# Regrouping of the units for the triangular inverses and a new rule for the step span of each group's inversion

A Trainium2 kernel in Tile, reviewed for correctness before it was run.

## The reference

~~~python
import numpy as np
import jax
import jax.numpy as jnp
def _softmax(x, axis=-1):
    return jax.nn.softmax(x, axis=axis)
def _gelu(x):
    return jax.nn.gelu(x, approximate=True)
def _silu(x):
    return jax.nn.silu(x)
def _sigmoid(x):
    return jax.nn.sigmoid(x)
def _layernorm(x, axis=-1, eps=1e-05):
    m = jnp.mean(x, axis=axis, keepdims=True)
    v = jnp.var(x, axis=axis, keepdims=True)
    return (x - m) / jnp.sqrt(v + eps)
def _scatter_add(tgt, idx, src, axis=0):
    return tgt.at[idx].add(src)
def _segment_sum(src, seg, n):
    return jax.ops.segment_sum(src, seg, n)
kernel_name = 'mk_sandwich_d1_jaxref_r2_46a774'
def setup_inputs(seed: int=0):
    np.random.seed(seed)
    _w = jnp.asarray
    def _L0_attn_setup():
        import jax, jax.numpy as jnp
        import numpy as np
        from jax import lax
        B, T, D, H = (4, 2048, 512, 16)
        d = D // H
        key = jax.random.key(seed)
        k0, k1, k2, k3, k4 = jax.random.split(key, 5)
        s = 1.0 / np.sqrt(D)
        x = jax.random.normal(k0, (B, T, D), dtype=jnp.float32)
        Wv = jax.random.normal(k1, (D, D), dtype=jnp.float32) * s
        Wo = jax.random.normal(k2, (D, D), dtype=jnp.float32) * s
        Wg = jax.random.normal(k3, (H, D), dtype=jnp.float32) * s
        Wb = jax.random.normal(k4, (H, D), dtype=jnp.float32) * s
        return {'x': x, 'Wv': Wv, 'Wo': Wo, 'Wg': Wg, 'Wb': Wb}
    _L0_attn_in = _L0_attn_setup()
    def _L0_ffn_setup():
        import jax, jax.numpy as jnp
        import numpy as np
        LN_EPS = 0.001
        EPS = 1e-05
        QB = 128.0
        def ste_round(x):
            return x + jax.lax.stop_gradient(jnp.round(x) - x)
        key = jax.random.key(seed)
        k1, k2 = jax.random.split(key)
        x = jax.random.normal(k1, (4, 4096, 512), dtype=jnp.float32)
        weight = jax.random.normal(k2, (512, 512), dtype=jnp.float32) * 0.02
        ln_gamma = jnp.ones((512,), dtype=jnp.float32)
        ln_beta = jnp.zeros((512,), dtype=jnp.float32)
        return {'x': x, 'weight': weight, 'ln_gamma': ln_gamma, 'ln_beta': ln_beta}
    _L0_ffn_in = _L0_ffn_setup()
    _d = {'L0_attn_x': _L0_attn_in['x'], 'L0_attn_Wv': _L0_attn_in['Wv'], 'L0_attn_Wo': _L0_attn_in['Wo'], 'L0_attn_Wg': _L0_attn_in['Wg'], 'L0_attn_Wb': _L0_attn_in['Wb'], 'L0_ffn_weight': _L0_ffn_in['weight'], 'L0_ffn_ln_gamma': _L0_ffn_in['ln_gamma'], 'L0_ffn_ln_beta': _L0_ffn_in['ln_beta']}
    _x0 = _d['L0_attn_x']
    _d['L0_attn_x'] = jax.random.normal(jax.random.fold_in(jax.random.key(seed), 1), (4, 4096, 512), dtype=_x0.dtype)
    del _x0
    return _d
def reference(L0_attn_x, L0_attn_Wv, L0_attn_Wo, L0_attn_Wg, L0_attn_Wb, L0_ffn_weight, L0_ffn_ln_gamma, L0_ffn_ln_beta):
    def _L0_attn_ref(x, Wv, Wo, Wg, Wb):
        import jax, jax.numpy as jnp
        import numpy as np
        from jax import lax
        B, T, D, H = (4, 2048, 512, 16)
        d = D // H
        Bb, Tt, Dd = x.shape
        dd = Dd // H
        rk = x.reshape(Bb, Tt, H, dd)
        rk = rk / jnp.maximum(jnp.linalg.norm(rk, axis=-1, keepdims=True), 1e-12)
        wk = jnp.pad(rk[:, :-1], ((0, 0), (1, 0), (0, 0), (0, 0)))
        v = (x @ Wv.T).reshape(Bb, Tt, H, dd)
        gate = jax.nn.sigmoid(x @ Wg.T)
        beta = jax.nn.sigmoid(x @ Wb.T)
        def step(S, inp):
            rk_t, wk_t, v_t, g_t, b_t = inp
            pred = jnp.einsum('bhk,bhkd->bhd', wk_t, S)
            err = (v_t - pred) * b_t[..., None]
            S = S + wk_t[..., None] * err[..., None, :]
            o = jnp.einsum('bhk,bhkd->bhd', rk_t, S) * g_t[..., None]
            return (S, o)
        to_time = lambda a: jnp.moveaxis(a, 1, 0)
        xs = (to_time(rk), to_time(wk), to_time(v), to_time(gate), to_time(beta))
        S0 = jnp.zeros((Bb, H, dd, dd), x.dtype)
        _, out = lax.scan(step, S0, xs)
        out = jnp.moveaxis(out, 0, 1).reshape(Bb, Tt, Dd)
        return out @ Wo.T
    def _L0_ffn_ref(x, weight, ln_gamma, ln_beta):
        import jax, jax.numpy as jnp
        import numpy as np
        LN_EPS = 0.001
        EPS = 1e-05
        QB = 128.0
        def ste_round(x):
            return x + jax.lax.stop_gradient(jnp.round(x) - x)
        mu = jnp.mean(x, axis=-1, keepdims=True)
        var = jnp.var(x, axis=-1, keepdims=True)
        xn = (x - mu) * jax.lax.rsqrt(var + LN_EPS) * ln_gamma + ln_beta
        beta = jnp.mean(jnp.abs(weight))
        w_q = jnp.clip(ste_round(weight / (beta + EPS)), -1.0, 1.0)
        gamma = jnp.max(jnp.abs(xn))
        xq = jnp.clip(xn * QB / gamma, -QB + EPS, QB - EPS)
        y = jnp.einsum('bsd,du->bsu', xq, w_q)
        return y * (gamma * beta / QB)
    x = L0_attn_x
    x = x + _layernorm(_L0_attn_ref(_layernorm(x, axis=-1), L0_attn_Wv, L0_attn_Wo, L0_attn_Wg, L0_attn_Wb), axis=-1)
    x = x + _layernorm(_L0_ffn_ref(_layernorm(x, axis=-1), L0_ffn_weight, L0_ffn_ln_gamma, L0_ffn_ln_beta), axis=-1)
    return x
_drawn_inputs = setup_inputs
def setup_inputs(seed=0):
    import zlib
    import numpy as np
    out = dict(_drawn_inputs(seed))
    spreads = {'L0_ffn_ln_gamma': (1.0, 0.2), 'L0_ffn_ln_beta': (0.0, 0.1)}
    factors = {}
    for name, (base, spread) in spreads.items():
        noise = np.random.default_rng([zlib.crc32(name.encode()), seed]).standard_normal(out[name].shape)
        drawn = base * np.exp(spread * noise) if base else spread * noise
        out[name] = jnp.asarray(drawn.astype(out[name].dtype))
    for name, factor in factors.items():
        out[name] = (out[name] * factor).astype(out[name].dtype)
    return out
~~~

## The kernel before

This version passed the check below.

~~~python
from contextlib import ExitStack
import concourse.bass as bass
import concourse.tile as tile
from concourse import bass_isa, mybir
from concourse.masks import make_identity
from concourse._compat import with_exitstack
F32 = mybir.dt.float32
AF = mybir.ActivationFunctionType
ALU = mybir.AluOpType
AX = mybir.AxisListType
P = 128
LN_EPS_OUTER = 1e-5
LN_EPS_FFN = 1e-3
EPS = 1e-5
QB = 128.0
ROUND = 12582912.0
@with_exitstack
def kernel_body(
    ctx: ExitStack,
    tc: tile.TileContext,
    x: bass.AP,
    wv: bass.AP,
    wo: bass.AP,
    wg: bass.AP,
    wb: bass.AP,
    wf: bass.AP,
    ln_g: bass.AP,
    ln_b: bass.AP,
    out: bass.AP,
):
    nc = tc.nc
    B, T, D = x.shape
    H = wg.shape[0]
    DH = D // H
    KC = D // P
    NU = T // DH
    HQ = P // DH
    NQ = H // HQ
    assert D == 512 and DH == 32 and HQ == B == 4 and T % (4 * DH) == 0
    const = ctx.enter_context(tc.tile_pool(name="const", bufs=1))
    dram = ctx.enter_context(tc.tile_pool(name="dram", bufs=1, space=bass.MemoryType.DRAM))
    psum = ctx.enter_context(tc.tile_pool(name="psum", bufs=4, space=bass.MemoryType.PSUM))
    x1_d = dram.tile([NU, P, D], F32, name="x1_d")
    xn_d = dram.tile([NU, P, D], F32, name="xn_d")
    h_d = dram.tile([NU, P, D], F32, name="h_d")
    v_d = dram.tile([NU, P, D], F32, name="v_d")
    def bank(name):
        return psum.tile([P, 512], F32, tag="bank", name=name)
    def quad(name):
        return psum.tile([P, 4, 512], F32, tag="quad", name=name, bufs=1)
    ident = const.tile([P, P], F32, name="ident")
    make_identity(nc, ident)
    mhalf = const.tile([P, H], F32, name="mhalf")
    nc.gpsimd.memset(mhalf, -0.5)
    gmax = const.tile([P, NU], F32, name="gmax")
    negm = const.tile([P, NU], F32, name="negm")
    lng = const.tile([P, KC], F32, name="lng")
    lnb = const.tile([P, KC], F32, name="lnb")
    wq = const.tile([P, KC, D], F32, name="wq")
    beta = const.tile([P, 1], F32, name="beta")
    eps2 = const.tile([P, 1], F32, name="eps2")
    def bcast(ap, shape, axis):
        return ap.unsqueeze(axis).to_broadcast(shape)
    def quarters(b):
        return slice(b * DH, (b + 1) * DH)
    def power(pool, t, name):
        r = pool.tile([P, 1], F32, tag="rstd", name=f"rstd_{name}")
        nc.gpsimd.tensor_tensor(r, t, mhalf[:, 0:1], ALU.pow)
        return r
    def rstd_of(pool, var, eps, name):
        t = pool.tile([P, 1], F32, tag="vpe", name=f"vpe_{name}")
        nc.gpsimd.tensor_scalar_add(t, var, eps)
        return power(pool, t, name)
    def mean_var(pool, src, name):
        st = pool.tile([P, 6], F32, tag="st", name=f"st_{name}")
        nc.vector.bn_stats(st, src)
        mv = pool.tile([P, 2], F32, tag="mv", name=f"mv_{name}")
        nc.vector.bn_aggr(mv, st)
        return mv
    with ExitStack() as ph1:
        once = ph1.enter_context(tc.tile_pool(name="once", bufs=1))
        mneg = once.tile([P, DH], F32, name="mneg")
        diag = once.tile([P, DH], F32, name="diag")
        nc.gpsimd.memset(mneg, -1.0)
        nc.gpsimd.memset(diag, 1.0)
        for b in range(B):
            s = quarters(b)
            nc.gpsimd.affine_select(
                out=mneg[s, :], in_=mneg[s, :], compare_op=ALU.is_gt, fill=0.0,
                base=0, pattern=[[1, DH]], channel_multiplier=-1,
            )
        S = once.tile([P, B, NQ, P], F32, name="state")
        NBD = 2
        tbds = []
        for i in range(NBD):
            tbds.append(once.tile([P, H, P], F32, name=f"tbd_{i}"))
        wvbT = once.tile([P, KC, D + 2 * H], F32, name="wvbT")
        woT = once.tile([P, KC, D], F32, name="woT")
        wk = ph1.enter_context(tc.tile_pool(name="wk", bufs=2))
        stat = ph1.enter_context(tc.tile_pool(name="stat", bufs=6))
        cx = [{} for _ in range(NU)]
        sizes = [4, 6, 6]
        NP = 4
        sizes += [2 * NP] * ((NU - sum(sizes)) // (2 * NP))
        firsts = [sum(sizes[:g]) for g in range(len(sizes))]
        assert sum(sizes) == NU
        pairs = {}
        by_seq = "p k (b t) -> p k b t"
        by_head = "p (h d) -> p h d"
        half = D // 2
        HH = H // 2
        def load(i):
            xt = wk.tile([P, D], F32, tag="x", name=f"x_{i}", bufs=4)
            cx[i]["x"] = xt
            for b in range(B):
                nc.sync.dma_start(out=xt[quarters(b), :], in_=x[b, i * DH : (i + 1) * DH, :])
        def x_stats(i):
            cx[i]["mv"] = mean_var(stat, cx[i]["x"], f"a{i}")
        def x_norm(i):
            my = cx[i]
            mv = my.pop("mv")
            rs = rstd_of(stat, mv[:, 1:2], LN_EPS_OUTER, f"a{i}")
            nc.gpsimd.tensor_scalar_mul(negm[:, i : i + 1], mv[:, 0:1], -1.0)
            nb = stat.tile([P, 1], F32, tag="nb", name=f"nb_a{i}")
            nc.gpsimd.tensor_tensor(nb, negm[:, i : i + 1], rs, ALU.mult)
            my["rs"], my["nb"] = rs, nb
        def keys(i):
            my = cx[i]
            my["h"] = wk.tile([P, D], F32, tag="h", name=f"h_{i}")
            nc.scalar.activation(my["h"], my.pop("x"), AF.Identity, bias=my["nb"], scale=my["rs"])
            nc.sync.dma_start(out=h_d[i], in_=my["h"])
        def keys_turn(i):
            my = cx[i]
            h = my["h"]
            ps = bank(f"ps_hT_{i}")
            for k in range(KC):
                nc.tensor.transpose(ps[:, k * P : (k + 1) * P], h[:, k * P : (k + 1) * P], ident)
            hT = wk.tile([P, KC, P], F32, tag="hT", name=f"hT_{i}", bufs=3)
            hN = wk.tile([P, KC, P], F32, tag="hN", name=f"hN_{i}", bufs=3)
            my["hT"], my["hN"] = hT, hN
            nc.scalar.copy(hT.rearrange("p k t -> p (k t)"), ps)
            nc.scalar.copy(
                hN.rearrange(by_seq, b=B)[:, :, :, : DH - 1],
                ps.rearrange("p (k b t) -> p k b t", k=KC, b=B)[:, :, :, 1:],
            )
            if i > 0:
                nc.gpsimd.tensor_copy(
                    cx[i - 1]["hN"].rearrange(by_seq, b=B)[:, :, :, DH - 1 :],
                    hT.rearrange(by_seq, b=B)[:, :, :, 0:1],
                )
            if i == NU - 1:
                nc.gpsimd.memset(hN.rearrange(by_seq, b=B)[:, :, :, DH - 1 :], 0.0)
        def key_squares(i):
            my = cx[i]
            my["sq"] = wk.tile([P, D], F32, tag="sq", name=f"sq_{i}", bufs=1)
            nc.scalar.activation(my["sq"], my.pop("h"), AF.Square)
        def key_sums(i):
            my = cx[i]
            my["ss"] = stat.tile([P, H], F32, tag="ss", name=f"ss_{i}")
            nc.vector.tensor_reduce(
                my["ss"], my.pop("sq").rearrange(by_head, h=H), AX.X, ALU.add
            )
        def key_norms(i):
            my = cx[i]
            ss = my.pop("ss")
            nc.gpsimd.tensor_scalar_max(ss, ss, 1e-24)
            rn = stat.tile([P, H], F32, tag="rn", name=f"rn_{i}")
            nc.gpsimd.tensor_tensor(rn, ss, mhalf, ALU.pow)
            nrm = stat.tile([P, H], F32, tag="nrm", name=f"nrm_{i}")
            nc.gpsimd.tensor_tensor(nrm, ss, rn, ALU.mult)
            my["rn"], my["nrm"] = rn, nrm
        def values(i):
            my = cx[i]
            if i == 0:
                ps = bank("ps_g0")
                for k in range(KC):
                    nc.tensor.matmul(
                        ps[:, :H], lhsT=my["hT"][:, k, :], rhs=wvbT[:, k, D + H :],
                        start=(k == 0), stop=(k == KC - 1),
                    )
                my["gate"] = once.tile([P, H], F32, name="g0")
                nc.scalar.activation(my["gate"], ps[:, :H], AF.Sigmoid)
            my["v"] = wk.tile([P, D], F32, tag="v", name=f"v_{i}")
            my["ps_v"] = ps = bank(f"ps_v1_{i}")
            for k in range(KC):
                nc.tensor.matmul(
                    ps[:, : half + 2 * H], lhsT=my["hN"][:, k, :], rhs=wvbT[:, k, half:],
                    start=(k == 0), stop=(k == KC - 1),
                )
            gb = stat.tile([P, 2, H], F32, tag="gb", name=f"gb_{i}")
            nc.scalar.activation(
                gb, ps[:, half : half + 2 * H].rearrange("p (a h) -> p a h", a=2), AF.Sigmoid
            )
            gr = stat.tile([P, H], F32, tag="gr", name=f"gr_{i}", bufs=22)
            first = my["gate"] if i == 0 else cx[i - 1]["gate"]
            nc.sync.dma_start(out=gr[1:, :], in_=gb[: P - 1, 1, :])
            nc.sync.dma_start(
                out=gr[::DH, :], in_=first[(0 if i == 0 else DH - 1) :: DH, :]
            )
            my["beta"], my["gate"], my["gr"] = gb[:, 0, :], gb[:, 1, :], gr
        def values_out(i, lo):
            my = cx[i]
            s = slice(lo, lo + half)
            hs = slice(lo // DH, lo // DH + HH)
            nc.vector.tensor_tensor(
                my["v"][:, s].rearrange(by_head, h=HH),
                my.pop("ps_v")[:, :half].rearrange(by_head, h=HH),
                bcast(my["nrm"][:, hs], [P, HH, DH], 2), ALU.mult,
            )
            if lo == 0:
                nc.sync.dma_start(out=v_d[i], in_=my.pop("v"))
        def values_rest(i):
            my = cx[i]
            my["ps_v"] = ps = bank(f"ps_v0_{i}")
            for k in range(KC):
                nc.tensor.matmul(
                    ps[:, :half], lhsT=my["hN"][:, k, :], rhs=wvbT[:, k, :half],
                    start=(k == 0), stop=(k == KC - 1),
                )
        def masks(i):
            return nc.vector if i < sizes[0] else nc.gpsimd
        def writes(i):
            my = cx[i]
            bet = stat.tile([P, H], F32, tag="bet", name=f"bet_{i}", bufs=22)
            nc.gpsimd.tensor_tensor(bet, my["beta"], my["rn"], ALU.mult)
            nc.gpsimd.tensor_tensor(bet, bet, my["rn"], ALU.mult)
            my["bet"] = bet
            mb = wk.tile([P, H, DH], F32, tag="mb", name=f"mb_{i}", bufs=1)
            masks(i).tensor_tensor(
                mb.rearrange("p (j q) t -> p j q t", j=HQ),
                bcast(bet.rearrange("p (q j) -> p j q", j=HQ), [P, HQ, NQ, DH], 3),
                mneg.unsqueeze(1).unsqueeze(1).to_broadcast([P, HQ, NQ, DH]), ALU.mult,
            )
            my["mb"] = mb
        def gates(i):
            gr = cx[i]["gr"]
            nc.gpsimd.tensor_tensor(gr, gr, cx[i]["rn"], ALU.mult)
        def grams(i):
            my = cx[i]
            hT = my["hT"]
            my["ps_g"] = ps = quad(f"ps_gram_{i}")
            for q in range(NQ):
                for j in range(HQ):
                    rows = quarters(j)
                    nc.tensor.matmul(
                        ps[:, j, q * P : (q + 1) * P], lhsT=hT[rows, q, :],
                        rhs=hT[rows, q, :], start=True, stop=True,
                    )
        def blocks(i):
            my = cx[i]
            if i % 2 == 0:
                pairs[i // 2] = wk.tile(
                    [P, 2, H, DH], F32, tag="nat", name=f"nat_{i}", bufs=NP + 1
                )
            nat = pairs[i // 2][:, i % 2]
            ps = my.pop("ps_g")
            for b in range(B):
                s = quarters(b)
                nc.scalar.copy(
                    nat[s].rearrange("p (j q) t -> p j q t", j=HQ),
                    ps[s].rearrange("p j (q t) -> p j q t", q=NQ)[:, :, :, s],
                )
            my["nat"] = nat
        def masked(i):
            nat = cx[i].pop("nat")
            masks(i).tensor_tensor(nat, nat, cx[i].pop("mb"), ALU.mult)
        def invert(g):
            np_ = sizes[g] // 2
            pair = firsts[g] // 2
            na = wk.tile([P, NP, DH, DH], F32, tag="na", name=f"na_{g}", bufs=1)[:, :np_]
            def into(a):
                nc.vector.transpose(na[:, a], pairs.pop(pair + a).rearrange("p u h t -> p t (u h)"))
            def product(s, prs):
                m = DH - 1 - s
                pr = wk.tile([P, NP * (DH // 2) ** 2], F32, tag="pr", name=f"pr_{g}_{s}", bufs=1)
                prs[s] = pr[:, : np_ * m * s].rearrange("p (a t n) -> p a t n", a=np_, n=s)
                nc.vector.tensor_tensor(
                    prs[s], bcast(na[:, :, s + 1 :, s], [P, np_, m, s], 3),
                    bcast(na[:, :, s, :s], [P, np_, m, s], 2), ALU.mult,
                )
            def add(s, prs):
                nc.vector.tensor_tensor(
                    na[:, :, s + 1 :, :s], na[:, :, s + 1 :, :s], prs.pop(s), ALU.add
                )
            def ones():
                nc.vector.tensor_copy(
                    na.rearrange("p a t s -> p a (t s)")[:, :, :: DH + 1],
                    bcast(diag, [P, np_, DH], 1),
                )
            def out(a):
                q = wk.tile([P, 2, H, DH], F32, tag="q", name=f"q_{g}_{a}", bufs=NP + 1)
                nc.vector.transpose(q.rearrange("p u h t -> p t (u h)"), na[:, a])
                for w in range(2):
                    cx[2 * (pair + a) + w]["q"] = q[:, w]
            START = 190
            prs = {}
            ops = [(2 * DH * DH, into, (a,)) for a in range(np_)]
            for s in range(1, DH - 1):
                size = START + np_ * s * (DH - 1 - s)
                ops += [(size, product, (s, prs)), (size, add, (s, prs))]
            ops += [(START, ones, ())] + [(2 * DH * DH, out, (a,)) for a in range(np_)]
            whole = sum(o[0] for o in ops)
            for size, f, args in ops:
                f(*args)
                yield size / whole
        inv = {"ops": None, "done": 0.0, "due": 0.0, "steps": 1}
        def inverses(share):
            inv["due"] += share / inv["steps"]
            while inv["ops"] is not None and inv["done"] < inv["due"] - 1e-9:
                d = next(inv["ops"], None)
                if d is None:
                    inv["ops"] = None
                else:
                    inv["done"] += d
        def fetch(i):
            my = cx[i]
            for t, src in (("h", h_d), ("v", v_d)):
                my[t] = wk.tile([P, D], F32, tag=f"{t}2", name=f"{t}2_{i}", bufs=3)
                nc.sync.dma_start(out=my[t], in_=src[i])
        def expand(i):
            q = cx[i].pop("q")
            for b in range(B):
                s = quarters(b)
                nc.scalar.copy(tbds[i % NBD][s, :, s], q[s])
        def apply(i):
            my = cx[i]
            tbd = tbds[i % NBD]
            psu = bank(f"ps_u_{i}")
            psw = bank(f"ps_w_{i}")
            for qq in range(NQ):
                for src, ps in ((my["v"], psu), (my["h"], psw)):
                    for j in range(HQ):
                        hd = qq * HQ + j
                        nc.tensor.matmul(
                            ps[quarters(j), qq * P : (qq + 1) * P],
                            lhsT=src[:, hd * DH : (hd + 1) * DH], rhs=tbd[:, j * NQ + qq, :],
                            start=True, stop=True,
                        )
            ut = wk.tile([P, NQ, P], F32, tag="ut", name=f"ut_{i}", bufs=1)
            nc.scalar.copy(ut.rearrange("p q t -> p (q t)"), psu)
            wt = wk.tile([P, NQ, P], F32, tag="wt", name=f"wt_{i}", bufs=1)
            nc.scalar.mul(wt.rearrange("p q t -> p (q t)"), psw, -1.0)
            my["ut"], my["wt"] = ut, wt
        def errors(i):
            my = cx[i]
            ut, wt = my.pop("ut"), my.pop("wt")
            ps = bank(f"ps_f_{i}")
            for q in range(NQ):
                nc.tensor.matmul(
                    ps[:, q * P : (q + 1) * P], lhsT=ut[:, q, :], rhs=ident, is_transpose=True,
                    start=(q == 0), stop=False, skip_group_check=True,
                )
            for q in range(NQ):
                for b in range(B):
                    s = quarters(b)
                    nc.tensor.matmul(
                        ps[s, q * P : (q + 1) * P], lhsT=wt[:, q, s], rhs=S[:, b, q, :],
                        start=False, stop=(q == NQ - 1), skip_group_check=True,
                    )
            if i < NU - 1:
                my["e"] = wk.tile([P, D], F32, tag="e", name=f"e_{i}", bufs=1)
                nc.vector.tensor_tensor(
                    my["e"].rearrange(by_head, h=H), ps.rearrange(by_head, h=H),
                    bcast(my["bet"], [P, H, DH], 2), ALU.mult,
                )
            my["o"] = wk.tile([P, D], F32, tag="o", name=f"o_{i}")
            nc.vector.tensor_tensor(my["o"], my["v"], ps, ALU.subtract)
        def outputs(i):
            o3 = cx[i]["o"].rearrange(by_head, h=H)
            nc.gpsimd.tensor_tensor(o3, o3, bcast(cx[i]["gr"], [P, H, DH], 2), ALU.mult)
        def grow(i):
            my = cx[i]
            if i == NU - 1:
                return
            h, e = my["h"], my.pop("e")
            psd = quad(f"ps_ds_{i}")
            for q in range(NQ):
                for b in range(B):
                    s = quarters(b)
                    nc.tensor.matmul(
                        psd[:, b, q * P : (q + 1) * P], lhsT=h[s, q * P : (q + 1) * P],
                        rhs=e[s, q * P : (q + 1) * P], start=True, stop=True,
                    )
            for j in range(HQ):
                s = quarters(j)
                nc.vector.tensor_tensor(
                    S[s, :, :, s], psd[s].rearrange("p b (q d) -> p b q d", q=NQ)[:, :, :, s],
                    S[s, :, :, s], ALU.add,
                )
        def again(i):
            xr = wk.tile([P, D], F32, tag="xr", name=f"xr_{i}", bufs=3)
            cx[i]["xr"] = xr
            for b in range(B):
                nc.sync.dma_start(out=xr[quarters(b), :], in_=x[b, i * DH : (i + 1) * DH, :])
        def turned(i, src, name):
            ps = bank(f"ps_{name}_{i}")
            for k in range(KC):
                nc.tensor.transpose(ps[:, k * P : (k + 1) * P], src[:, k * P : (k + 1) * P], ident)
            return ps
        def squares(i, src, name, **kw):
            junk = wk.tile([P, D], F32, tag="junk", name=f"junk_{name}{i}", bufs=1)
            acc = stat.tile([P, 1], F32, tag="acc", name=f"acc_{name}{i}")
            nc.scalar.activation(junk, src, AF.Square, accum_out=acc, **kw)
            return acc
        def out_turn(i):
            my = cx[i]
            ps = turned(i, my.pop("o"), "oT")
            my["oT"] = wk.tile([P, KC, P], F32, tag="oT", name=f"oT_{i}", bufs=1)
            nc.scalar.copy(my["oT"].rearrange("p k t -> p (k t)"), ps)
        def project(i):
            my = cx[i]
            oT = my.pop("oT")
            my["ps_wo"] = ps = bank(f"ps_wo_{i}")
            for k in range(KC):
                nc.tensor.matmul(
                    ps, lhsT=oT[:, k, :], rhs=woT[:, k, :], start=(k == 0), stop=(k == KC - 1)
                )
            var = squares(i, ps, "b", scale=D**-0.5)
            my["rs_b"] = rstd_of(stat, var, LN_EPS_OUTER, f"b{i}")
        def residual(i):
            my = cx[i]
            x1 = wk.tile([P, D], F32, tag="x1", name=f"x1_{i}", bufs=6)
            nc.vector.scalar_tensor_tensor(
                x1, my.pop("ps_wo"), my.pop("rs_b"), my.pop("xr"), op0=ALU.mult, op1=ALU.add
            )
            nc.sync.dma_start(out=x1_d[i], in_=x1)
            my["x1"] = x1
        def x1_stats(i):
            my = cx[i]
            var = squares(i, my["x1"], "c", bias=negm[:, i : i + 1])
            t = stat.tile([P, 1], F32, tag="vpe", name=f"vpe_c{i}")
            nc.gpsimd.tensor_scalar(
                t, var, (1.0 + LN_EPS_FFN) / D, LN_EPS_OUTER * LN_EPS_FFN, ALU.mult, ALU.add
            )
            rs = power(stat, t, f"c{i}")
            nb = stat.tile([P, 1], F32, tag="nb", name=f"nb_c{i}")
            nc.gpsimd.tensor_tensor(nb, negm[:, i : i + 1], rs, ALU.mult)
            my["rs"], my["nb"] = rs, nb
        def x1_norm(i):
            my = cx[i]
            my["h3"] = wk.tile([P, D], F32, tag="h3", name=f"h3_{i}")
            nc.scalar.activation(
                my["h3"], my["x1"], AF.Identity, bias=my["nb"], scale=my["rs"]
            )
        def x1_turn(i):
            my = cx[i]
            ps = turned(i, my.pop("h3"), "xn")
            my["xn"] = xn = wk.tile([P, D], F32, tag="xn", name=f"xn_{i}", bufs=3)
            for k in range(KC):
                nc.scalar.activation(
                    xn[:, k * P : (k + 1) * P], ps[:, k * P : (k + 1) * P], AF.Identity,
                    bias=lnb[:, k : k + 1], scale=lng[:, k : k + 1],
                )
        def largest(i):
            xn = cx[i]["xn"]
            nc.vector.tensor_reduce(
                gmax[:, i : i + 1], xn, AX.X, ALU.max, apply_absolute_value=True
            )
            nc.sync.dma_start(out=xn_d[i], in_=xn)
        def ternary(i):
            my = cx[i]
            xn = my.pop("xn")
            my["ps_y"] = ps = bank(f"ps_y_{i}")
            for k in range(KC):
                nc.tensor.matmul(
                    ps, lhsT=xn[:, k * P : (k + 1) * P], rhs=wq[:, k, :],
                    start=(k == 0), stop=(k == KC - 1),
                )
            var = squares(i, ps, "y", scale=D**-0.5)
            t = stat.tile([P, 1], F32, tag="vpe", name=f"vpe_y{i}")
            nc.gpsimd.tensor_tensor(t, var, eps2, ALU.add)
            my["rs_y"] = power(stat, t, f"y{i}")
        def finish(i):
            my = cx[i]
            y = wk.tile([P, D], F32, tag="y", name=f"y_{i}")
            nc.vector.scalar_tensor_tensor(
                y, my.pop("ps_y"), my.pop("rs_y"), my.pop("x1"), op0=ALU.mult, op1=ALU.add
            )
            for b in range(B):
                nc.sync.dma_start(out=out[b, i * DH : (i + 1) * DH, :], in_=y[quarters(b), :])
        raws = {}
        def bring(name, w):
            r = raws[name] = [
                wk.tile([P, 2, H, DH], F32, tag="q", name=f"raw_{name}{n}", bufs=NP + 1)
                .rearrange("p u h t -> p u (h t)") for n in range(2)
            ]
            src = w.rearrange("(o p) i -> p o i", p=P)
            for n in range(2):
                nc.sync.dma_start(out=r[n], in_=src[:, 2 * n : 2 * n + 2, :])
        def bring_small(name, w):
            raws[name] = wk.tile([P, D], F32, tag="xr", name=f"raw_{name}", bufs=3)[:H]
            nc.sync.dma_start(out=raws[name], in_=w)
        def turn_weight(name, wt, sums=None):
            r = raws.pop(name)
            for k in range(KC):
                ps = bank(f"ps_{name}_{k}")
                for o in range(KC):
                    nc.tensor.transpose(
                        ps[:, o * P : (o + 1) * P], r[o // 2][:, o % 2, k * P : (k + 1) * P], ident
                    )
                if sums is None:
                    nc.scalar.copy(wt[:, k, 0:D], ps)
                else:
                    nc.scalar.activation(
                        wt[:, k, 0:D], ps, AF.Identity, accum_out=sums[:, k : k + 1]
                    )
        def turn_small(name, wt):
            r = raws.pop(name)
            ps = bank(f"ps_{name}")
            for k in range(KC):
                nc.tensor.transpose(
                    ps[:, k * H : (k + 1) * H], r[:, k * P : (k + 1) * P], ident[:H, :H]
                )
            nc.scalar.copy(wt, ps[:, : KC * H].rearrange("p (k h) -> p k h", k=KC))
        def centred(w, sums):
            nc.vector.tensor_scalar_mul(sums, sums, -1.0 / D)
            for k in range(KC):
                nc.scalar.activation(w[:, k, :], w[:, k, :], AF.Identity, bias=sums[:, k : k + 1])
        wm = once.tile([P, KC], F32, name="wm")
        part = once.tile([P, KC], F32, name="part")
        bsum = once.tile([P, 1], F32, name="bsum")
        rbeta = once.tile([P, 1], F32, name="rbeta")
        def ternary_scale():
            nc.vector.tensor_reduce(part, wq, AX.X, ALU.add, apply_absolute_value=True)
            nc.vector.tensor_reduce(bsum, part, AX.X, ALU.add)
            ones = wk.tile([P, D], F32, tag="junk", name="ones", bufs=1)
            nc.gpsimd.memset(ones[:, :P], 1.0 / (D * D))
            ps = bank("ps_beta")
            nc.tensor.matmul(ps[:, 0:1], lhsT=ones[:, :P], rhs=bsum, start=True, stop=True)
            nc.scalar.copy(beta, ps[:, 0:1])
        def ternary_round():
            nc.vector.tensor_scalar_add(rbeta, beta, EPS)
            nc.vector.reciprocal(rbeta, rbeta)
            nc.vector.tensor_scalar(wq, wq, rbeta, ROUND, ALU.mult, ALU.add)
            nc.vector.tensor_scalar(wq, wq, ROUND, 1.0, ALU.subtract, ALU.min)
        def ternary_centre():
            nc.vector.tensor_scalar_max(wq, wq, -1.0)
            nc.vector.tensor_reduce(part, wq, AX.X, ALU.add)
            centred(wq, part)
            nc.vector.tensor_tensor(eps2, beta, beta, ALU.mult)
            nc.vector.reciprocal(eps2, eps2)
            nc.vector.tensor_scalar_mul(eps2, eps2, LN_EPS_OUTER)
        BACK, AHEAD = "chain's unit", "unit of the blocks"
        plan = (
            (AHEAD, 5, load), (BACK, 2, fetch), (BACK, 0, again),
            (BACK, 0, errors), (AHEAD, -1, blocks), (BACK, -1, out_turn), (AHEAD, 2, keys),
            (AHEAD, 1, key_squares), (AHEAD, 0, values), (BACK, -2, x1_stats),
            (BACK, 0, outputs), (AHEAD, -1, masked), (AHEAD, 0, writes),
            (AHEAD, 0, values_out, half), (AHEAD, 1, key_sums), (BACK, 0, grow),
            (BACK, -5, finish),
            (AHEAD, 3, x_stats), (BACK, 2, expand), (BACK, -2, x1_norm), (BACK, -1, project),
            0.15, (BACK, -1, residual),
            (AHEAD, 2, keys_turn), (AHEAD, 1, key_norms), (AHEAD, 3, x_norm),
            (AHEAD, -1, gates), (AHEAD, 0, values_rest), (AHEAD, 0, values_out, 0),
            (BACK, -3, x1_turn), 0.35, (BACK, -3, largest), (BACK, -4, ternary),
            (BACK, 1, apply), (AHEAD, 0, grams), 0.5,
        )
        lead = (
            (AHEAD, 5, load), (AHEAD, 1, key_squares), (AHEAD, 2, keys), (AHEAD, 3, x_stats),
            (AHEAD, 3, x_norm), (AHEAD, 0, values), (AHEAD, 1, key_sums), (AHEAD, 1, key_norms),
            (AHEAD, -1, blocks), (AHEAD, 2, keys_turn), (AHEAD, -1, masked), 0.3,
            (AHEAD, 0, values_out, half), (AHEAD, 0, values_rest), (AHEAD, 0, writes), 0.35,
            (AHEAD, 0, values_out, 0), (AHEAD, -1, gates), (AHEAD, 0, grams), 0.35,
        )
        FAR = 4 * NP + 3
        START = sizes[0] + 6
        steps = [(None, k) for k in range(START)]
        def most(i):
            held = [f - p + 2 * NP + 4 for p, f in zip(firsts, firsts[1:]) if p - 2 >= i]
            return i + min(held + [FAR])
        k = START - 1
        for i in range(-2, NU + 6):
            k += 1
            assert k <= most(i)
            steps.append((i, k))
            if k < most(i + 1) - 1:
                k += 1
                steps.append((None, k))
        at_k = {k: n for n, (_, k) in enumerate(steps)}
        at_i = {i: n for n, (i, _) in enumerate(steps) if i is not None}
        ready = [at_k[f + n] for f, n in zip(firsts, sizes)]
        spans = []
        for g, f in enumerate(firsts):
            begin = max(ready[g], spans[-1][1] if g else 0)
            end = at_i[f - 2]
            if g + 1 < len(sizes):
                end = min(end, max(begin + 1, ready[g + 1]))
            assert begin < end
            spans.append((begin, end))
        traced = nc.cur_bb.bb.instructions
        last = {}
        nosync = mybir.DependencyInfo(mybir.DependencyClass.NoSync, mybir.DependencyReason.DATA)
        done = set()
        def do(f, *args):
            if (f, args) not in done and 0 <= args[0] < NU:
                done.add((f, args))
                f(*args)
        def in_order(seen):
            for ins in traced[seen:]:
                if ins.engine in last:
                    tc.add_manual_dep(ins, last[ins.engine], nosync, reason="in the order given")
                last[ins.engine] = ins.name
            return len(traced)
        seen = len(traced)
        do(load, 0), do(load, 1)
        bring("wv", wv)
        bring_small("wb", wb), bring_small("wg", wg)
        do(load, 2), do(load, 3)
        nc.sync.dma_start(out=wq, in_=wf.rearrange("(k p) u -> p k u", p=P))
        bring("wo", wo)
        with nc.allow_non_contiguous_dma(reason="two short vectors, once"):
            nc.sync.dma_start(out=lng, in_=ln_g.rearrange("(k p) -> p k", p=P))
            nc.sync.dma_start(out=lnb, in_=ln_b.rearrange("(k p) -> p k", p=P))
        nc.vector.memset(S, 0.0)
        for f in (x_stats, x_norm, keys, keys_turn, key_squares):
            do(f, 0)
        for f in (x_stats, x_norm, keys):
            do(f, 1)
        do(load, 4)
        do(key_sums, 0), do(key_norms, 0)
        turn_weight("wv", wvbT)
        do(keys_turn, 1), do(key_squares, 1)
        turn_small("wb", wvbT[:, :, D : D + H])
        turn_small("wg", wvbT[:, :, D + H :])
        do(x_stats, 2), do(x_norm, 2)
        for t_ in tbds:
            nc.vector.memset(t_, 0.0)
        between = {
            0: (ternary_scale,), 1: (lambda: turn_weight("wo", woT, wm), ternary_round),
            2: (lambda: centred(woT, wm), ternary_centre),
        }
        seen = in_order(seen)
        for n, (i, k) in enumerate(steps):
            for g, (begin, end) in enumerate(spans):
                if begin == n:
                    inv.update(ops=invert(g), done=0.0, due=0.0, steps=end - begin)
            for item in lead if i is None else plan:
                if isinstance(item, float):
                    inverses(item)
                    continue
                base = i if item[0] == BACK else k
                if base is not None:
                    do(item[2], base + item[1], *item[3:])
            if any(end == n + 1 for _, end in spans):
                inverses(1.0)
            for f in between.get(n, ()):
                f()
            seen = in_order(seen)
        for n in range(2):
            y = wk.tile([P, D], F32, tag="y", name=f"y_free{n}")
            nc.gpsimd.memset(y[:, 0:1], 0.0)
    with ExitStack() as ph2:
        once = ph2.enter_context(tc.tile_pool(name="once2", bufs=1))
        wk = ph2.enter_context(tc.tile_pool(name="wk2", bufs=1))
        TOP = QB - EPS
        gpart = once.tile([P, 1], F32, name="gpart")
        nc.vector.tensor_reduce(gpart, gmax, AX.X, ALU.max)
        gamma = once.tile([P, 1], F32, name="gamma")
        nc.gpsimd.partition_all_reduce(gamma, gpart, P, bass_isa.ReduceOp.max)
        qs = once.tile([P, 1], F32, name="qs")
        nc.vector.reciprocal(qs, gamma)
        nc.vector.tensor_scalar_mul(qs, qs, QB)
        ys = once.tile([P, 1], F32, name="ys")
        nc.vector.tensor_scalar(ys, gamma, beta, 1.0 / QB, ALU.mult, ALU.mult)
        ys2 = once.tile([P, 1], F32, name="ys2")
        nc.vector.tensor_tensor(ys2, ys, ys, ALU.mult)
        num = once.tile([P, NU], mybir.dt.int32, name="num")
        nc.gpsimd.iota(num, pattern=[[1, NU]], base=0, channel_multiplier=0)
        col = once.tile([P, NU], F32, name="col")
        nc.vector.tensor_copy(col, num)
        nc.gpsimd.iota(num[:, 0:1], pattern=[[1, 1]], base=0, channel_multiplier=1)
        row = once.tile([P, 1], F32, name="row")
        nc.vector.tensor_copy(row, num[:, 0:1])
        ahead = once.tile([P, NU], F32, name="ahead")
        nc.vector.tensor_scalar(ahead, col, row, None, ALU.is_gt)
        ps = bank("ps_gm")
        nc.tensor.transpose(ps[:, :P], gmax, ident)
        umax = once.tile([P, 1], F32, name="umax")
        nc.vector.tensor_reduce(umax, ps[:, :P], AX.X, ALU.max)
        again_ = once.tile([P, 1], F32, name="again")
        nc.vector.tensor_scalar(again_, umax, qs, TOP, ALU.mult, ALU.is_le)
        nc.vector.tensor_scalar(again_, again_, -1.0, 1.0, ALU.mult, ALU.add)
        ps = bank("ps_place")
        nc.tensor.matmul(ps[:, 0:1], lhsT=ahead, rhs=again_, start=True, stop=True)
        place = once.tile([P, 1], F32, name="place")
        nc.vector.tensor_copy(place, ps[:, 0:1])
        hit = once.tile([P, NU + 1], F32, name="hit")
        nc.vector.tensor_scalar(hit[:, :NU], col, place, again_, ALU.is_equal, ALU.mult)
        both = once.tile([P, 2], F32, name="both")
        nc.vector.tensor_copy(both[:, 0:1], row)
        nc.vector.memset(both[:, 1:2], 1.0)
        ps = bank("ps_list")
        nc.tensor.matmul(ps[0:1, :NU], lhsT=both[:, 0:1], rhs=hit[:, :NU], start=True, stop=True)
        nc.tensor.matmul(ps[0:1, NU : NU + 1], lhsT=both[:, 1:2], rhs=again_, start=True, stop=True)
        todo = once.tile([1, NU + 1], mybir.dt.int32, name="todo")
        nc.vector.tensor_copy(todo, ps[0:1, : NU + 1])
        count = nc.values_load(
            todo[0:1, NU : NU + 1], min_val=0, max_val=NU,
            skip_runtime_bounds_check_because="a count of units",
        )
        with tc.For_i(0, count, 1) as n:
            u = nc.values_load(
                todo[0:1, bass.ds(n, 1)], engines=[mybir.EngineType.SP], min_val=0,
                max_val=NU - 1, skip_runtime_bounds_check_because="the number of a unit",
            )
            xq = wk.tile([P, D], F32, tag="xq", name="xq")
            nc.sync.dma_start(out=xq, in_=xn_d[bass.ds(u, 1)].rearrange("o p d -> (o p) d"))
            x1 = wk.tile([P, D], F32, tag="x1", name="x1")
            nc.sync.dma_start(out=x1, in_=x1_d[bass.ds(u, 1)].rearrange("o p d -> (o p) d"))
            nc.vector.tensor_scalar(xq, xq, qs, TOP, ALU.mult, ALU.min)
            nc.vector.tensor_scalar_max(xq, xq, -TOP)
            ps = bank("ps_again")
            for k in range(KC):
                nc.tensor.matmul(
                    ps, lhsT=xq[:, k * P : (k + 1) * P], rhs=wq[:, k, :],
                    start=(k == 0), stop=(k == KC - 1),
                )
            y = wk.tile([P, D], F32, tag="y", name="y_again")
            var = wk.tile([P, 1], F32, tag="var", name="var")
            nc.scalar.activation(y, ps, AF.Square, scale=D**-0.5, accum_out=var)
            nc.gpsimd.tensor_scalar(var, var, ys2, LN_EPS_OUTER, ALU.mult, ALU.add)
            nc.gpsimd.tensor_tensor(var, var, mhalf[:, 0:1], ALU.pow)
            nc.gpsimd.tensor_tensor(var, var, ys, ALU.mult)
            nc.vector.scalar_tensor_tensor(y, ps, var, x1, op0=ALU.mult, op1=ALU.add)
            for b in range(B):
                nc.sync.dma_start(out=out[b, bass.ds(u * DH, DH), :], in_=y[quarters(b), :])
_INS = [
    "L0_attn_x", "L0_attn_Wv", "L0_attn_Wo", "L0_attn_Wg", "L0_attn_Wb",
    "L0_ffn_weight", "L0_ffn_ln_gamma", "L0_ffn_ln_beta",
]
def kernel(**inputs):
    import numpy as _np
    import concourse.bacc as _bacc
    import concourse.tile as _tile
    from concourse import mybir as _mybir
    from concourse.bass_utils import run_bass_kernel_spmd as _run
    nc = _bacc.Bacc("TRN2", target_bir_lowering=False, num_devices=1)
    arrays, args = {}, []
    for name in _INS:
        a = _np.ascontiguousarray(inputs[name])
        arrays[f"in_{name}_dram"] = a
        args.append(nc.dram_tensor(f"in_{name}_dram", a.shape, _mybir.dt.from_np(a.dtype), kind="ExternalInput").ap())
    shape = tuple(inputs["L0_attn_x"].shape)
    args.append(nc.dram_tensor("out_0_dram", shape, _mybir.dt.float32, kind="ExternalOutput").ap())
    with _tile.TileContext(nc, schedule_with_timeline_sim=True) as tc:
        kernel_body(tc, *args)
    r = _run(nc, [arrays], core_ids=[0])
    return r.results[0]["out_0_dram"]
~~~

## The change

The 128 time units are inverted in groups on the vector engine, and each group's work is spread in shares over the trace steps between the moment its blocks are ready and the moment the chain needs its results. The change starts with two groups of four, followed by two of six, then eights and a remainder group. Each span now runs to the step at which the chain expands the group's first unit, so the vector work is spread more evenly and the lookahead buffers are used in full.

~~~diff
--- before.py
+++ after.py
@@ -98,11 +98,12 @@
         woT = once.tile([P, KC, D], F32, name="woT")
         wk = ph1.enter_context(tc.tile_pool(name="wk", bufs=2))
         stat = ph1.enter_context(tc.tile_pool(name="stat", bufs=6))
         cx = [{} for _ in range(NU)]
-        sizes = [4, 6, 6]
+        sizes = [4, 4, 6, 6]
         NP = 4
         sizes += [2 * NP] * ((NU - sum(sizes)) // (2 * NP))
+        sizes += [NU - sum(sizes)] * (sum(sizes) < NU)
         firsts = [sum(sizes[:g]) for g in range(len(sizes))]
         assert sum(sizes) == NU
         pairs = {}
         by_seq = "p k (b t) -> p k b t"
@@ -582,10 +583,8 @@
         spans = []
         for g, f in enumerate(firsts):
             begin = max(ready[g], spans[-1][1] if g else 0)
             end = at_i[f - 2]
-            if g + 1 < len(sizes):
-                end = min(end, max(begin + 1, ready[g + 1]))
             assert begin < end
             spans.append((begin, end))
         traced = nc.cur_bb.bb.instructions
         last = {}
~~~

## The check

The check is the build for the chip, then a run in the instruction-level simulator with its race detector on. The run must end, and the outputs must be finite and agree with the reference within bounds. The ways it can end:

A. it passes
B. a data race: two accesses to the same memory (SBUF, PSUM or DRAM) that nothing orders, a PSUM bank conflict among them
C. a semaphore race: a wait that different increments can meet, or an increment or clear that is not ordered with a wait and can change what the wait sees
D. deadlock or hang: instructions wait on each other for ever, whether the build finds the cycle, the simulator stops, or the run times out
E. NaN or inf turns up in an output or on the way
F. wrong values: finite, but they differ from the reference by more than the check allows
G. a read of memory that was never written or still holds another tile's data, or an access out of bounds
H. the build refuses the kernel: no space, an operand or instruction that the hardware rules do not allow, or a check of the builder such as low-precision accumulation
I. the chip stops the program with an error

## The review, before the run

**Group list.** `sizes = [4, 4, 6, 6]` sums to 20. Thirteen eights bring it to 124, and the remainder line appends one 4, so `sum(sizes) == NU` holds with 18 groups. All sizes are even, so `firsts[g] // 2` still matches the `i % 2` pairing in `blocks`. The values of `np_` are 2, 3 and 4, all of which occurred before. `sizes[0]` is still 4, so `START` stays 10 and `masks` does not change.

**Steps.** Every step advances `k` by one, so step number equals `k`.
- `most(-2)` is 14, and `most(i)` is `i+16` up to i=2, `i+18` for 3..12 and `i+19` afterwards.
- The walk gives (-2,10), (-1,12), (0,14), (1,16), (2,18), (3,20), (4,22). It then has k = i+18 up to (12,30), a lead step 31, (13,32), and k = i+19 to the end.
- - `assert k <= most(i)` holds, with equality at i=2 and at every i from 4 on.

**Spans.** They are 4–10, 10–18, 18–24, 24–30, 30–37, 37–45, and then eight steps each. The group at 116 takes 125–133 and the last group (f=124) takes 133–141. `begin < end` holds everywhere and no two spans overlap. The single `na` and `pr` slots therefore serve one group at a time. `inverses(1.0)` drains the generator in the last step of each span.

**Results before use.** `expand(f)` runs in step `at_i[f - 2]`, which is exactly `end`. The last `out` is traced in step `end - 1` at the latest, so `cx[i].pop("q")` finds its tile.

**`nat`, 5 slots.** This deserves the least trust, because inversions now start after the next group's blocks have begun arriving. Scalar and gpsimd (vector instead of gpsimd for the first four units) write a pair, and the vector `into` frees it.
- Before step 18's `into`, pairs 4..8 are live, which is five.
- Before step 24's they are 7..11, again five. Before step 30's they are 10..14, and at step 37 they are 14..18.
- In steady state, step f+9 holds four pairs of the group plus the one opened by `blocks(f+8)`.
- A sixth pair comes at the earliest in the step after `begin`. All `into` calls fall in the `begin` step. For np_=4 each is 2048/67654 = 0.030 of the whole, four make 0.121, and the step's share is 0.125 or more. For np_=3 three make 0.115 against 0.167. For np_=2 two make 0.103 against 0.125 or more.

The need therefore reaches five and never six. That matches the `2 * NP + 4` term in `most`, which bounds `k` at the next group's start to f+10.

**`q`, 5 slots.** The outs are 0.103 to 0.121 of the work and fall in the last step of each span. In that step `expand` of the previous group's last unit comes earlier in `plan`, or, for the group at 4, already in step 16. At most four new tiles meet no older ones, which is looser than before. The raw `wv` and `wo` tiles on this tag are released by the end of step 1, and the first `out` comes in step 9.

**`gr` and `bet`, 22 slots.** They live from step k=i to the chain's unit i, a distance of at most 19, so 20 are live.

**Deadlock.** `in_order` chains each engine in trace order. Every tag fits in that order, so slot waits cannot close a cycle.

**PSUM.** Four `bank` slots and one four-bank `quad` fill the eight banks, unchanged. `ps_g` goes from `grams` to the next step's `blocks`, before `grow` takes the quad. `ps_y` crosses a lead step at i=12, as it did at i=8 before. With `ps_v1` and `keys_turn` that makes three banks, and `apply` also reaches three.

**Other carried tiles.** `mb` (one slot) is read by `masked` before `writes` refills it in both lists. `tbds`, `h2`, `v2`, `xr` and `x1` depend on chain offsets only, and `x`, `h`, `hT` and `hN` on lookahead offsets only. Neither set of offsets changed.

**Numerics and initialisation.** Each inverse is computed per unit by the same products and adds, so grouping does not alter values. `na[:, :np_]` is fully written by `into` before any read. SBUF sizes are unchanged.

Chances: A 93%, B 1%, C 0.5%, D 3%, E 0.5%, F 0.5%, G 0.5%, H 0.8%, I 0.2%.

Forecast: A

## The result

The version passed the check. It also gave the right result on a Trainium2 chip.

## An earlier try

An earlier version of this change deadlocked:

~~~text
DeadlockException: Deadlock detected!
Tile q_16_3_30349 (needed by I-30350, InstStreamTranspose from kernel.py::293) is waiting for a slot of tag 'q' of pool 'wk' (bufs=5); all of that tag's slots are held by q_15_2_29344, q_15_3_29346, q_16_0_30343, q_16_1_30345, q_16_2_30347.
If the tiles on a line above must be live at the same time, raise bufs= for their tag or give some of them another tag.
  line 746, in kernel: with _tile.TileContext(nc, schedule_with_timeline_sim=True) as tc:
~~~

From that version to this one:

~~~diff
--- before.py
+++ after.py
@@ -584,8 +584,6 @@
         for g, f in enumerate(firsts):
             begin = max(ready[g], spans[-1][1] if g else 0)
             end = at_i[f - 2]
-            if g + 1 < len(sizes):
-                end = min(end, max(begin + 1, ready[g + 1]))
             assert begin < end
             spans.append((begin, end))
         traced = nc.cur_bb.bb.instructions
~~~

## Which parts matter

Each of these was run through the same check:

- the change without its part at lines 102 to 105 (from `sizes = [4, 6, 6]`) of the kernel before: passed the check
- the change without its part at lines 586 to 587 (from `if g + 1 < len(sizes):`) of the kernel before: deadlocked ("DeadlockException: Deadlock detected! / Tile q_16_3_30349 (needed by I-30350, InstStreamTranspose from kernel.py::293) is waiting for a slot of tag 'q' of pool 'wk' (bufs=5); all of that tag's slots are held by q_15_2_29344, q_15_3_29346, q_16_0_30343, q_16_1_30345, q_16_2_30347. / If the tiles on a line above must be live at the same time, raise bufs= for their tag or give some of them another tag.")

## Why

**What the runs isolate.** The new group list together with the old clamp is the earlier try. The run that left out only the part at lines 586 to 587 deadlocks with the same message. The run without the `sizes` part passed, so without the clamp either list passes this check. The clamp was `end = min(end, max(begin + 1, ready[g + 1]))`.

**How the clamp broke the new list.** Step number equals `k`, and from unit 13 on `k` is `i + 19`. Group 16 has `f = 116` and eight units. Group 17 is the four-unit remainder at 124, so `ready[17]` is 128. The clamp gave group 16 the span 124–128 in place of a bound of `at_i[114]`, which is 133. Its four `out` calls then fell in step 127, where the chain is at unit 108.

In that step `(BACK, 2, expand)` has reached unit 110. Group 15 still has pairs 1, 2 and 3 live, because their units 111 to 115 are not yet expanded. Three old tiles and four new ones need seven slots, and the tag `q` has `NP + 1` = 5.

**The cycle, in code order.**
- `out(3)` of group 16, on vector in step 127, is the waiter.
- `errors(109)`, on vector in step 128, writes `o`.
- `out_turn(109)`, in step 129, copies the turned `o` on scalar.
- `expand(112)` in step 129 and `expand(113)` in step 130, on scalar, are the last readers of `q_15_2`.

`in_order` chains each engine in this order. `expand(111)` in step 128 depends on nothing behind the outs, so `q_15_1` can be released and `q_16_2` takes its slot. For `q_16_3` the next release is `q_15_2`. It stands behind a copy that needs a vector result queued behind the waiter. The message names exactly these tiles: `q_15_2`, `q_15_3` and `q_16_0` to `q_16_2` hold, and `q_16_3` waits.

**Why the kernel before fitted with the clamp.** Its groups from unit 16 on were all eights, and for each of them but the last, which was not clamped, the clamp moved `end` by one step, to `f + 16`. The outs fell at chain unit `f - 4`. By then `expand` had reached `f - 2`, which left one old pair. One plus four is five, with no slot spare.

**Why this version holds.** `end = at_i[f - 2]` puts the outs in the step before the chain's unit `f - 2`. `expand(f - 1)` is traced no later than that step and stands before `0.15` in `plan`. Every old `q` tile thus has its last reader earlier in code, and at most four tiles are live. Group 16 now spans 125–133 and group 17 spans 133–141. `expand(f)` is traced in step `end`, and `inverses(1.0)` has drained the generator one step earlier.

**The cost is paid in `nat`.** Inversions begin after `ready`, by up to four steps where another group follows and by five (133 against 128) for the last, so more pairs wait. At step 18, `blocks(17)` has filled pairs 4 to 8, which is five of five. The `into` calls that free group 2's pairs end within that step: three take 0.115 of the work against a share of 0.167. `blocks(18)` asks for the sixth pair in step 19. The bound `2 * NP + 4` in `most` keeps a group's end at the next group's start plus 10 or earlier. A larger constant there would ask for a sixth pair before the `into` calls. That is not run.

**Not settled.** The passing runs do not report occupancy, so five for `nat` and four for `q` are counts from the code. No run shows whether the wider spans are faster.

## On a chip

The version also gave the right result on a Trainium2 chip, so correctness is not left open for the run reported. Nothing shown gives its time on the chip, so whether the new spans help there remains open.

## The review in hindsight

The forecast was right. The deciding step was the one on `q`: "In that step `expand` of the previous group's last unit comes earlier in `plan`. At most four new tiles meet no older ones, which is looser than before." The left-out run shows that this tag is the one that runs out of slots if the clamp stays.

The spans were also worked out with real step numbers, including 125–133 and 133–141 for the last two groups, and the five `nat` slots were counted at steps 18, 24, 30 and 37.

One weakness is real but did not affect the forecast. The review gave its least trust to `nat` and treated `q` as merely looser. It did not work out what the removed clamp would do with the new four-unit tail. With `ready[17]` = 128 that count asks for seven live `q` tiles, and shows that the clamp cannot stay with the new list while the tag has five slots.

## What to carry to other kernels

When group sizes in a software pipeline change, recompute every bound that is derived from the next group's size. Here a short last group pulled the previous group's deadline forward and overfilled a tag, although the other groups still fitted. Count each tag's live tiles at the step where the new tiles are first written, with the release of the old ones placed in code order on its engine. When a deadline moves later, count both sides: the output tag gets room and the input tag may lose it.
